# A change to a kernel

A Trainium2 kernel in raw Bass. Each change is traced through the code before it is run; then its result is given, and at the end why.

## The inputs

From the reference program:

~~~python
kernel_name = 'mk_vit_tower_cls_d1_tok_img512_r4_086c2f'
~~~

The reference program's inputs, by name, type and shape:

~~~text
x: float32 [64, 2, 104, 104]
cls_tok: float32 [1, 1, 128]
L0_tok_gamma: float32 [10, 104, 104]
L0_tok_beta: float32 [10, 104, 104]
L0_tok_W: float32 [128, 10, 8, 8]
L0_tok_b: float32 [128]
L0_attn_Wq: float32 [128, 128]
L0_attn_Wk: float32 [128, 128]
L0_attn_Wv: float32 [128, 128]
L0_attn_memory0: float32 [128, 128]
L0_ffn_W: float32 [7, 160, 160]
L0_ffn_b: float32 [7, 160]
~~~

## The kernel

This version passes the check below. Parts that the changes do not touch are left out, as marked.

~~~python
from contextlib import ExitStack
import concourse.bass as bass
from concourse import mybir
F32 = mybir.dt.float32
F32R = mybir.dt.float32r
ALU = mybir.AluOpType
ACT = mybir.ActivationFunctionType
AX = mybir.AxisListType
P = 128
B = 64
E = 128
S = 104
HALF = 4
N = S // (2 * HALF)
PATCHES = N * N
SHIFTS = 5
LR = 0.01
LN_EPS = 1e-5
TOK_EPS = 1e-7
PIXELS = 2 * SHIFTS * S * S
TILES = (PATCHES + 1) // 2
PER_GROUP = 4
GROUPS = (TILES + PER_GROUP - 1) // PER_GROUP
TOKENS = 2 * PER_GROUP
COLS = TOKENS * B
EARLY = 5
WARM = 14
EARLY_SHIFTS = 2
LEAD = 2
START = -LEAD * PER_GROUP
CONV_END = 71
ROW_SLOTS = 4
ROW = (N + N + 1) * B
RING = 2 * N
G_SLOTS = 10
VALUE_SLOTS = 8
STATE_SLOTS = 8
H_SLOTS = 5
H2_SLOTS = 4
OUT_SLOTS = 3
PRODUCTS = 3
TERM_ROWS = PRODUCTS * TOKENS * 2
STAT_CHUNKS = [(0, 16), (16, 16), (32, 20), (52, 16), (68, 16), (84, 8), (92, 12)]
STATS = [(0, 4, "mid", 3), (100, 4, "mid", 3), (0, 4, "edge", 2), (100, 4, "edge", 2),
         (4, 48, "edge", 3), (52, 48, "edge", 3)] + [(4 * q, 4, "mid", 5) for q in range(1, 25)]
WQ, WK, WV, MEM, IDENT, SAME, BIAS, OWN = range(8)
def tokens_of(g):
    return range(TOKENS * g, min(TOKENS * g + TOKENS, PATCHES))
def tiles_of(g):
    return range(PER_GROUP * g, min(PER_GROUP * g + PER_GROUP, TILES))
def pieces(g):
    cuts, out = [tokens_of(g)[0], tokens_of(g)[-1] + 1], []
    cuts[1:1] = [t for t in tokens_of(g)[1:] if t % RING == 0]
    for a, z in zip(cuts, cuts[1:]):
        mid = a + (z - a + 1) // 2 if z - a > 4 else z
        out += [(a, mid - a)] + ([(mid, z - mid)] if mid < z else [])
    return out
def conv_items(g):
    return [(g, s, a, n) for s in range(SHIFTS) for a, n in pieces(g)]
LATE_ITEMS = [item for g in range(EARLY - 1, GROUPS) for item in conv_items(g) if g >= EARLY or item[1] >= EARLY_SHIFTS]
LATE_COST = [n for _, _, _, n in LATE_ITEMS]
FIRST = (6, 3, 2, 1, 1, 1, 1, 1)
def late_item_step(i):
    if i < sum(FIRST):
        return START + next(k for k in range(len(FIRST)) if i < sum(FIRST[:k + 1]))
    return int(sum(LATE_COST[sum(FIRST):i]) / sum(LATE_COST[sum(FIRST):]) * CONV_END)
ITEM_STEPS = [late_item_step(i) for i in range(len(LATE_ITEMS))]
GROUP_STEP = {g: max(st for (gi, _, _, _), st in zip(LATE_ITEMS, ITEM_STEPS) if gi == g) for g in range(EARLY - 1, GROUPS)}
def last_group_of_row(r):
    return (N * r + N - 1) // TOKENS
TAIL = PER_GROUP * (GROUPS - 4)
BACK = 4
def sum_step(t):
    return t - t % PER_GROUP + 1 + t % PER_GROUP // 2
def add_step(g):
    return PER_GROUP * g + 2 * PER_GROUP - 1
def affine_step(g):
    return add_step(g) + 1 + PER_GROUP
def finish_step(t):
    return affine_step(t // PER_GROUP) + 1 + t % PER_GROUP
LAST = GROUPS - 2
LAST_TILES = range(PER_GROUP * LAST, TILES)
EARLY_ROWS = 4
BY_SCALAR = ((2, 4), (3, 4))
def pool_scales(r, s):
    return SHIFTS * (r - 1) + s + 1 - len([at for at in BY_SCALAR if at <= (r, s)])
FIRST_SCALES = (-7, -5, -4, -3, -2)
def scale_step(r, s):
    if r == EARLY_ROWS:
        return FIRST_SCALES[s]
    g = last_group_of_row(r - 2)
    steps = [st for (gi, si, _, _), st in zip(LATE_ITEMS, ITEM_STEPS) if gi == g and si == s]
    return 1 + max(steps)
LATE_SCALES = [(r, s, scale_step(r, s)) for r in range(EARLY_ROWS, N) for s in range(SHIFTS)]
def tower(nc, x_rows, x_windows, first_offsets, first_gamma, gamma, beta, weight, smalls, cls_tok, out, parked):
    with ExitStack() as ctx:
        def sb(name, shape, dtype=F32):
            return ctx.enter_context(nc.sbuf_tensor(name, shape, dtype))
        def pb(name):
            return ctx.enter_context(nc.psum_tensor(name, [P, 512], F32))
        def sem(name):
            return ctx.enter_context(nc.semaphore(name))
        images = sb("images", [P, S, S])
        rows = sb("rows", [P, ROW_SLOTS, 2 * N + 1, B])
        gam = sb("gam", [P, SHIFTS, PATCHES])
        gam_first = sb("gam_first", [P, SHIFTS, N])
        bet = sb("bet", [P, SHIFTS, PATCHES])
        wt = sb("wt", [P, SHIFTS, E])
        small = sb("small", [P, 8, E])
        scaled = sb("scaled", [P, SHIFTS, RING, B])
        g_t = sb("g_t", [P, G_SLOTS, COLS])
        g_high = sb("g_high", [P, 2, COLS], F32R)
# ... lines 113 to 117 left out
        terms = sb("terms", [P, GROUPS, E], F32R)
        term_parts = sb("term_parts", [P, 2, 2, 2, E], F32R)
# ... lines 120 to 122 left out
        zeros = sb("zeros", [P, E])
        ones = sb("ones", [P, E])
# ... lines 125 to 159 left out
        turn_ps = pb("turn")
# ... lines 161 to 164 left out
        second_ps = pb("second_ps")
# ... lines 166 to 178 left out
        first_offsets_in = sem("first_offsets_in")
        row_in = [sem(f"row_in{i}") for i in range(ROW_SLOTS)]
        images_in = [sem(f"images_in{i}") for i in range(len(STAT_CHUNKS))]
        terms_parked = sem("terms_parked")
        terms_in = sem("terms_in")
# ... lines 184 to 187 left out
        zeros_ready = sem("zeros_ready")
# ... lines 189 to 199 left out
        table_low_ready = sem("table_low_ready")
# ... lines 201 to 211 left out
        scaled_first = sem("scaled_first")
        scaled_rows = sem("scaled_rows")
        scaled_by_scalar = sem("scaled_by_scalar")
        conv_step = sem("conv_step")
        group_done = sem("group_done")
        g_ready = sem("g_ready")
        early_terms = sem("early_terms")
# ... lines 219 to 243 left out
        def tile_no(t):
            return t + 2
        def states_to(t):
            return 1 + 2 * (t + 1)
        def gain_of(t):
            return ln2_gain[:, ln2_col(t):ln2_col(t) + 1]
        def shift_of(t):
            return ln2_shift[:, ln2_col(t):ln2_col(t) + 1]
        def out_bank(g):
            return {LAST - 1: conv_ps[0], LAST: conv_ps[1], LAST + 1: vr_ps}.get(g, out_ps)
        def turn_bank(g):
            return turn_ps if g <= LAST else conv_ps[0]
        def vr_bank(t):
            return turn_ps if t >= TAIL + PER_GROUP and t % 2 else vr_ps
        def rho_of(t):
            return last_rstd[:, t - LAST_TILES[0]:t - LAST_TILES[0] + 1] if t in LAST_TILES else rstd[
                :, t // PER_GROUP, t % PER_GROUP:t % PER_GROUP + 1]
        def high_of(g):
            return last_high[:] if g > LAST else g_high[:, g % 2, 0:len(tiles_of(g)) * E]
        def low_of(g):
            return last_low[:] if g > LAST else g_low[:, g % 2, 0:len(tiles_of(g)) * E]
        def ln2_tiles(g):
            return LAST_TILES if g == LAST else tiles_of(g)
        def ln2_part(buf, g):
            return buf[:, g + BACK, PER_GROUP:PER_GROUP + len(ln2_tiles(g)) + (g == 0)]
        def banks_of(t):
            g = t // PER_GROUP
            if g == LAST - 1:
                return conv_ps[0], conv_ps[1]
            return (turn_ps, None) if g > LAST else (first_ps, second_ps)
        def ln2_col(t):
            return t if t < PER_GROUP else t + 1
        def ln2_cols(g):
            return ln2_col(ln2_tiles(g)[0]), ln2_col(ln2_tiles(g)[-1]) + (2 if g == 0 else 1)
        def wait_scaled(eng, s, a, n):
            last = (a + n - 1) // N
            if a // N == 0:
                eng.wait_ge(scaled_first, s + 1)
            if (last, s) in BY_SCALAR:
                eng.wait_ge(scaled_by_scalar, BY_SCALAR.index((last, s)) + 1)
            elif last > 0:
                eng.wait_ge(scaled_rows, pool_scales(last, s))
        def wait_group(eng, g):
            if g < EARLY:
                eng.wait_ge(g_whole, g + 1)
            else:
                eng.wait_ge(g_ready, g + 1)
        def tile_of(buf, slots, t):
            at = (t % PER_GROUP) * E
            return buf[t // PER_GROUP % slots][:, at:at + E]
        def scale_shift(eng, r, s):
            offsets = (r if s < 3 else r - 1) % ROW_SLOTS
            right = N + (s - 1) % 2
            window = rows[:, r % ROW_SLOTS, 0:N] if s == 0 else rows[:, offsets, right:right + N]
            gains = (gam_first[:, s] if r == 0 else gam[:, s, r * N:r * N + N]).unsqueeze(2).to_broadcast([P, N, B])
            at = r % 2 * N
            return eng.tensor_tensor(scaled[:, s, at:at + N], window, gains, ALU.mult)
        block = ctx.enter_context(nc.Block())
        @block.sync
        def _(sp):
            def load_row(r):
                if r >= ROW_SLOTS:
                    sp.wait_ge(scaled_rows, pool_scales(r - 3, SHIFTS - 1))
                    sp.wait_ge(scaled_by_scalar, len([at for at in BY_SCALAR if at[0] <= r - 3]))
                sp.dma_start(rows[:, r % ROW_SLOTS], x_windows[:, r]).then_inc(row_in[r % ROW_SLOTS], 16)
            def load_images(i):
                row, count = STAT_CHUNKS[i]
                sp.dma_start(images[:, row:row + count], x_rows[:, row:row + count]).then_inc(images_in[i], 16)
            def store(g):
                sp.wait_ge(result_ready, g + 1)
                count = len(tiles_of(g))
                block_of = result[g % OUT_SLOTS].rearrange("p (k e) -> p k e", e=E)
                for half in range(2):
                    sp.dma_start(out[:, bass.ds(1 + TOKENS * g + half, count, 2)],
                                 block_of[half * B:half * B + B, 0:count]).then_inc(stored[g % OUT_SLOTS], 16)
            sp.dma_start(gam_first[:], first_gamma).then_inc(first_gamma_in, 16)
            sp.dma_start(rows[:, 0, 0:N], x_windows[:, 0, 0:N]).then_inc(row_in[0], 16)
            sp.dma_start(wt[:], weight).then_inc(weight_in, 16)
            sp.dma_start(rows[:, 0, N:2 * N + 1], x_windows[:, 0, N:2 * N + 1]).then_inc(first_right_in, 16)
            sp.dma_start(rows[:, ROW_SLOTS - 1, N:2 * N + 1], first_offsets).then_inc(first_offsets_in, 16)
            sp.dma_start(gam[:], gamma).then_inc(gamma_in, 16)
            sp.dma_start(bet[:], beta).then_inc(beta_in, 16)
            sp.dma_start(small[:], smalls).then_inc(small_in, 16)
            load_row(1)
            load_images(0)
            load_images(1)
            load_images(2)
            load_row(2)
            load_images(3)
            load_images(4)
            sp.wait_ge(scaled_first, SHIFTS)
            load_row(3)
            load_images(5)
            load_images(6)
            sp.wait_ge(terms_zero, 1)
            sp.wait_ge(terms_parked, 32)
            full = PATCHES // TOKENS
            for prod, part in enumerate((0, 1, 0)):
                at, src = prod * 2 * TOKENS, parked[0:full * TOKENS, :, part].rearrange("(g j) k e -> (j k) g e", j=TOKENS)
                sp.dma_start(terms[at:at + 2 * TOKENS, 0:full].bitcast(F32), src).then_inc(terms_in, 16)
                sp.dma_start(terms[at:at + 2, full].bitcast(F32), parked[full * TOKENS, :, part]).then_inc(terms_in, 16)
            load_row(4)
            next_row = 5
            for t in range(START, TAIL):
                while next_row < N and (next_row - 3 < EARLY_ROWS or scale_step(next_row - 3, SHIFTS - 1) < t):
# ... lines 349 to 370 left out
        def _(pe):
            def conv(item):
# ... lines 373 to 379 left out
                if a + n == tokens_of(g)[-1] + 1:
                    last.then_inc(conv_step, 1)
                    if s == SHIFTS - 1 and g >= EARLY:
                        cols = len(tokens_of(g)) * B
                        pe.matmul(conv_ps[g % 2][:, 0:cols], terms[:, g], own_scales[:, 0:cols], start=False, stop=True,
                                  skip_group_check=True).then_inc(group_done, 1)
            def conv_shifts(g, a, z):
                for item in conv_items(g):
                    if a <= item[1] < z:
                        conv(item)
            def late_conv(t, half):
                share = [i for i, st in enumerate(ITEM_STEPS) if st == t]
                mid = (len(share) + 1) // 2
                for i in share[:mid] if half == 0 else share[mid:]:
                    conv(LATE_ITEMS[i])
            def early(g):
                if g > 0:
                    pe.wait_ge(g_whole, g)
                    pe.wait_ge(h_ready, g)
                pe.matmul(turn_ps[:, 0:COLS], terms[:, g], own_scales[:], start=True, stop=True).then_inc(early_terms, 1)
# ... lines 400 to 438 left out
            def step(t):
                g, i = t // PER_GROUP, t % PER_GROUP
                if t == START:
                    late_conv(t, 0)
                if i == 0 and g + LEAD < GROUPS:
                    turn(g + LEAD)
                if t > START:
                    late_conv(t, 0)
                if t + PER_GROUP >= 0:
                    vr(t + PER_GROUP)
                if i == 1 and g + LEAD + 1 < EARLY:
                    early(g + LEAD + 1)
                late_conv(t, 1)
                if i == 0 and g >= 0:
                    if g > 0:
                        pe.wait_ge(state_ready, states_to(t - 1))
                    products(g)
                    if g > 0:
                        pe.wait_ge(h2_ready, tile_no(t - PER_GROUP - 1))
                        reads(g - 1)
            def tail():
                g = TAIL // PER_GROUP
                turn(LAST)
                turn(LAST + 1)
                pe.wait_ge(state_ready, states_to(TAIL - 1))
                products(g)
                vr(TAIL + 4)
                pe.wait_ge(h_ready, LAST + 1)
                vr(TAIL + 5)
                pe.wait_ge(h2_ready, tile_no(TAIL - PER_GROUP - 1))
                reads(g - 1)
                vr(TAIL + 6)
                vr(TAIL + 7)
                pe.wait_ge(h_ready, GROUPS)
                products(g + 1)
                vr(TAIL + 8)
                vr(TAIL + 9)
                pe.wait_ge(h2_ready, tile_no(TAIL - 1))
                reads(g)
                vr(TAIL + 10)
                vr(TAIL + 11)
                vr(TAIL + 12)
                pe.wait_ge(state_ready, states_to(TAIL + 3))
                products(LAST)
                products(LAST + 1)
                pe.wait_ge(state_ready, states_to(TAIL + 7))
                reads(g + 1)
                reads(LAST)
                reads(LAST + 1)
# ... lines 488 to 493 left out
            pe.wait_ge(gamma_in, 16)
            pe.wait_ge(beta_in, 16)
            pe.wait_ge(ones_ready, 1)
            for blk, ps in enumerate((turn_ps, second_ps)):
                count = P if blk == 0 else PATCHES - P
                for kind, table in enumerate((bet, gam)):
                    for s in range(SHIFTS):
                        last = pe.matmul(ps[0:count, kind * E:kind * E + E], table[:, s, blk * P:blk * P + count],
                                         wt[:, s], start=(kind == 0 and s == 0), stop=(kind == 1 and s == SHIFTS - 1),
                                         skip_group_check=True)
                    if kind == 0:
                        pe.matmul(ps[0:count, 0:E], ones[:, 0:count], small[:, BIAS], start=False, stop=False,
                                  skip_group_check=True)
                last.then_inc(tables_done, 1)
            pe.wait_ge(centered, 3)
            pe.matmul(out_ps[:, 0:E], wk_c[:], wq_c[:], start=True, stop=True, skip_group_check=True)
# ... lines 510 to 513 left out
            pe.wait_ge(cls_t_ready, 1)
            pe.wait_ge(w_vr_ready, 2)
            pe.matmul(vr_ps[:, 0:2 * E], cls_t[:], w_vr[:], start=True, stop=True).then_inc(vr_done, 1)
            conv_shifts(2, 0, SHIFTS)
            pe.wait_ge(vr_ready, 1)
            pe.matmul(first_ps[:, 0:E], values[:, VALUE_SLOTS - 1, 0], values[:, VALUE_SLOTS - 1, 1], start=False,
                      stop=True, skip_group_check=True).then_inc(cls_state_done, 1)
            conv_shifts(3, 0, 4)
            pe.wait_ge(sums_ready, 2)
            pe.wait_ge(w_low_ready, 1)
            pe.matmul(out_ps[:, 2 * E:2 * E + 2], small[:, SAME], sums[:], start=True,
                      stop=True).then_inc(image_sums_done, 1)
            conv_shifts(3, 4, SHIFTS)
            conv_shifts(EARLY - 1, 0, EARLY_SHIFTS)
            pe.wait_ge(scale_cols_ready, 1)
            pe.matmul(out_ps[:, 0:B], scale_cols[:], small[:, IDENT, 0:B], start=True,
                      stop=True).then_inc(scale_rows_done, 1)
            pe.wait_ge(own_scales_ready, 1)
            pe.wait_ge(state_ready, 1)
            pe.matmul(out_ps[:, 0:E], cls_t[:], state[:, STATE_SLOTS - 1, 1], start=True,
                      stop=True).then_inc(out_done, 1)
            pe.wait_ge(terms_in, 16 * 2 * PRODUCTS)
            pe.wait_ge(table_low_ready, 2)
            early(0)
            for t in range(START, TAIL):
                step(t)
            tail()
        @block.scalar
        def _(act):
            def group_out(g):
                cols = len(tokens_of(g)) * B
                if g < EARLY:
                    act.wait_ge(conv_step, SHIFTS * (g + 1))
                else:
                    act.wait_ge(group_done, g - EARLY + 1)
                if g >= G_SLOTS:
                    act.wait_ge(out_done, tile_no(tiles_of(g - G_SLOTS)[-1]))
                act.copy(g_t[:, g % G_SLOTS, 0:cols], conv_ps[g % 2][:, 0:cols]).then_inc(g_ready, 1)
            def scale_here(r, s):
                act.wait_ge(row_in[r % ROW_SLOTS], 16)
                act.wait_ge(gamma_in, 16)
                act.wait_ge(conv_step, SHIFTS * last_group_of_row(r - 2) + s + 1)
                offsets = (r if s < 3 else r - 1) % ROW_SLOTS
                right = N + (s - 1) % 2
                for j in range(N):
                    last = act.activation(scaled[:, s, r % 2 * N + j], rows[:, offsets, right + j], ACT.Identity,
                                          scale=gam[:, s, r * N + j:r * N + j + 1])
                last.then_inc(scaled_by_scalar, 1)
            def high(g):
                wait_group(act, g)
                if 2 <= g <= LAST:
                    act.wait_ge(vr_done, tile_no(tiles_of(g - 2)[-1]))
                act.copy(high_of(g), g_t[:, g % G_SLOTS, 0:len(tiles_of(g)) * E]).then_inc(high_ready, 1)
# ... lines 567 to 585 left out
            def finish_next(t):
                last = finish(t)
                if t % PER_GROUP == PER_GROUP - 1:
                    last.then_inc(result_ready, 1)
            def finish_cls():
                act.wait_ge(ln2_affine_ready, 1)
                act.activation(cls_result[:], cls_h2[:], ACT.Identity, scale=ln2_gain[:, PER_GROUP:PER_GROUP + 1],
                               bias=ln2_shift[:, PER_GROUP:PER_GROUP + 1])
            def step(t):
                g, i = t // PER_GROUP, t % PER_GROUP
                if i == 0 and g + LEAD < GROUPS:
                    high(g + LEAD)
                if t < 0 and i == 0:
                    rows_out(g + LEAD)
                if t + PER_GROUP >= 0:
                    values_out(t + PER_GROUP)
                if t >= 0 and i == 0 and g + LEAD < GROUPS:
                    rows_out(g + LEAD)
                if t == finish_step(0):
                    finish_cls()
                for k in range(TILES):
                    if finish_step(k) == t:
                        finish_next(k)
                for done, st in GROUP_STEP.items():
                    if st == t:
                        group_out(done)
            def tail():
                rows_out(LAST)
                values_out(TAIL + 4)
                high(LAST)
                rows_out(LAST + 1)
                values_out(TAIL + 5)
                high(LAST + 1)
                values_out(TAIL + 6)
                values_out(TAIL + 7)
                for t in range(TAIL - 13, TAIL - 6):
                    finish_next(t)
                for t in LAST_TILES:
                    values_out(t)
                for t in range(TAIL - 6, LAST_TILES[0]):
                    finish_next(t)
                finish(TILES - 1).then_inc(result_ready, 1)
                act.wait_ge(stored[LAST % OUT_SLOTS], 32 * (LAST // OUT_SLOTS))
                finish(TILES - 2).then_inc(result_ready, 1)
                act.wait_ge(result_ready, LAST + 2)
                act.wait_ge(last_three_ready, 1)
                act.dma_start(out[:, bass.ds(2 + TOKENS * LAST, PER_GROUP, 2)],
                              result[LAST % OUT_SLOTS].rearrange("p (k e) -> p k e", e=E)[B:P]).then_inc(last_stored, 16)
            act.dma_start(cls_col[:], cls_tok.rearrange("(e o) -> e o", o=1)).then_inc(cls_in, 16)
            act.dma_start(cls_h[B:P], cls_tok.partition_broadcast(B)).then_inc(cls_in, 16)
            act.wait_ge(zeros_ready, 1)
            act.copy(terms[:], zeros[:].unsqueeze(1).to_broadcast([P, GROUPS, E])).then_inc(terms_zero, 1)
            act.wait_ge(cls_in, 32)
            act.wait_ge(cls_padded, 1)
            act.copy(cls_t[:, B:P], cls_col[:].to_broadcast([P, B])).then_inc(cls_t_ready, 1)
            act.wait_ge(small_in, 16)
            act.wait_ge(ones_ready, 1)
# ... lines 643 to 664 left out
            act.wait_ge(rho_ready, 1)
            act.activation(values[:, VALUE_SLOTS - 1].rearrange("p a e -> p (a e)"), vr_ps[:, 0:2 * E], ACT.Identity,
                           scale=cls_rho[:]).then_inc(vr_ready, 1)
            scale_here(2, 4)
            group_out(2)
            act.wait_ge(cls_state_done, 1)
            act.copy(state[:, STATE_SLOTS - 1, 1], first_ps[:, 0:E]).then_inc(state_ready, 1)
            group_out(3)
            act.wait_ge(image_power_ready, 1)
            act.copy(scale_cols[:, 0:TERM_ROWS].rearrange("p (r k) -> p r k", k=2),
                     moments[:, 5:7].unsqueeze(1).to_broadcast([P, TERM_ROWS // 2, 2])).then_inc(scale_cols_ready, 1)
            scale_here(3, 4)
            for t in range(START, TAIL):
                step(t)
            tail()
        @block.vector
        def _(dve):
            def whole(g):
                dve.wait_ge(early_terms, g + 1)
                dve.wait_ge(g_ready, g + 1)
                dve.tensor_tensor(g_t[:, g % G_SLOTS], turn_ps[:, 0:COLS], g_t[:, g % G_SLOTS],
                                  ALU.add).then_inc(g_whole, 1)
# ... lines 687 to 724 left out
            def ln2_stats_of(t):
                dve.wait_ge(h2_ready, tile_no(t))
                dve.bn_stats(ln2_stats[:, ln2_col(t)], tile_of(h2, H2_SLOTS, t)).then_inc(ln2_stats_ready, 1)
            def add_cls():
                dve.wait_ge(out_done, 1)
                dve.scalar_tensor_tensor(cls_h2[B:P], out_ps[B:P, 0:E], cls_rho[B:P], cls_h[B:P], ALU.mult,
                                         ALU.add).then_inc(h2_ready, 1)
            def cls_stats():
                dve.wait_ge(h2_ready, 1)
                dve.bn_stats(ln2_stats[:, PER_GROUP], cls_h2[:]).then_inc(ln2_stats_ready, 1)
            def group_stats(g):
                for t in tiles_of(g):
                    ln2_stats_of(t)
# ... lines 738 to 743 left out
            def ln2_variance(g):
                a, z = ln2_cols(g)
                dve.wait_ge(ln2_mv_ready, g + 1)
                dve.tensor_scalar(ln2_part(var, g), ln2_mv[:, a:z, 1], LN_EPS, None, ALU.add).then_inc(ln2_var_ready, 1)
# ... lines 748 to 756 left out
            def step(t):
                g, i = t // PER_GROUP, t % PER_GROUP
                ahead = g + LEAD
                fresh = [] if ahead >= GROUPS else list(tiles_of(ahead)[0:3] if i == 1 else tiles_of(ahead)[3:] if i == 2 else [])
                for k in range(TILES):
                    if sum_step(k) == t:
                        first_state(k)
                        if fresh:
                            ln1_stats_of(fresh.pop(0))
                        if k < TILES - 1:
                            second_state(k)
                        if fresh:
                            ln1_stats_of(fresh.pop(0))
                for k in fresh:
                    ln1_stats_of(k)
                if t == -3:
                    add_cls()
                if t == -2:
                    cls_stats()
                for k in range(GROUPS):
                    if add_step(k) == t - 1:
                        group_stats(k)
                for k in range(GROUPS):
                    if add_step(k) == t:
                        for m in tiles_of(k):
                            add_out(m)
                for k in range(GROUPS):
                    if add_step(k) == t - 1:
                        ln2_moments(k)
                        ln2_variance(k)
                if i == 2 and ahead < GROUPS:
                    ln1_moments(tiles_of(ahead))
                    ln1_variance(tiles_of(ahead), var[:, ahead, 0:PER_GROUP])
                if i == 2 and ahead + 1 < EARLY:
                    whole(ahead + 1)
                for k in range(GROUPS):
                    if affine_step(k) == t:
                        ln2_affine(k)
# ... lines 795 to 879 left out
            dve.memset(ones[:], 1.0)
            dve.memset(var[:], 1.0)
            dve.memset(unit, 1.0)
            dve.memset(powers[:, 10:11], LN_EPS)
            dve.memset(powers[:, 11:12], -1.0 / E).then_inc(ones_ready, 1)
            dve.wait_ge(first_gamma_in, 16)
            dve.wait_ge(row_in[0], 16)
            for s in range(SHIFTS):
                if s == 1:
                    dve.wait_ge(first_right_in, 16)
                if s == 3:
                    dve.wait_ge(first_offsets_in, 16)
                scale_shift(dve, 0, s).then_inc(scaled_first, 1)
            dve.wait_ge(small_in, 16)
            for i, w in enumerate((WQ, WK)):
                dve.bn_stats(w_stats[:, i], small[:, w]).then_inc(weight_stats_done, 1)
            dve.wait_ge(weight_stats_done, 2)
            for i in range(2):
# ... lines 898 to 903 left out
            dve.bn_aggr(ln1_mv[:, 0], ln1_stats[:, 0]).then_inc(ln1_mv_ready, 1)
            dve.wait_ge(ln1_mv_ready, 1)
            dve.tensor_scalar(cls_var[:], ln1_mv[:, 0, 1:2], LN_EPS, None, ALU.add).then_inc(ln1_var_ready, 1)
            for i, (row, count) in enumerate(STAT_CHUNKS):
                dve.wait_ge(images_in[i], 16)
                for j, (first, n, cols, _) in enumerate(STATS):
                    if row <= first + n - 1 < row + count:
# ... lines 911 to 954 left out
            dve.wait_ge(scale_parts_step, 2)
            dve.tensor_tensor(own_scales[:].rearrange("p (j b) -> p j b", b=B),
                              scale_rows.unsqueeze(1).to_broadcast([P, TOKENS, B]),
                              small[:, OWN, 0:TOKENS].unsqueeze(2).to_broadcast([P, TOKENS, B]),
                              ALU.mult).then_inc(own_scales_ready, 1)
            whole(0)
            for t in range(START, TAIL):
# ... lines 962 to 964 left out
        def _(pool):
# ... lines 966 to 971 left out
            def low(g):
                pool.wait_ge(high_ready, g + 1)
                pool.tensor_tensor(low_of(g), g_t[:, g % G_SLOTS, 0:len(tiles_of(g)) * E], high_of(g),
                                   ALU.subtract).then_inc(low_ready, 1)
# ... lines 976 to 982 left out
            def ln2_power(g):
                pool.wait_ge(ln2_var_ready, g + 1)
                pool.tensor_tensor(ln2_part(rstd, g), ln2_part(var, g), powers[:, 0:len(ln2_tiles(g))],
                                   ALU.pow).then_inc(ln2_rstd_ready, 1)
            def step(t):
                g, i = t // PER_GROUP, t % PER_GROUP
                if i == 0 and g + LEAD < GROUPS:
                    low(g + LEAD)
                if i == 3 and g + LEAD < GROUPS:
                    power(g + LEAD)
                for r, s, st in LATE_SCALES:
                    if st == t:
                        scale(r, s)
            def tail():
                ln2_power(LAST - 4)
                low(LAST)
                low(LAST + 1)
                pool.wait_ge(ln1_var_ready, LAST + 2)
                pool.tensor_tensor(last_rstd[:], last_var[:], powers[:, 0:PER_GROUP + 1], ALU.pow).then_inc(rho_ready, 1)
                for g in range(LAST - 3, LAST + 1):
                    ln2_power(g)
            pool.memset(powers[:, 0:9], -0.5)
            pool.memset(powers[:, 9:10], 0.5).then_inc(consts_ready, 1)
            for a, z in ((0, 2), (2, 4), (4, 6), (6, len(STATS))):
                _, n_rows, cols, w = STATS[a]
                count = n_rows * (S - 2 * HALF if cols == "mid" else 2 * HALF)
                pool.memset(stat_w[:, 0, 2 * a:2 * z], float(w * count // 2))
                last = pool.memset(stat_w[:, 1, 2 * a:2 * z], float(w))
            last.then_inc(consts_ready, 1)
            pool.wait_ge(gamma_in, 16)
            for r in range(1, EARLY_ROWS):
                for s in range(SHIFTS):
                    if r == 2 and s == 0:
                        pool.wait_ge(consts_ready, 2)
                        pool.wait_ge(ln1_var_ready, 1)
                        pool.tensor_tensor(cls_rho[:], cls_var[:], powers[:, 0:1], ALU.pow).then_inc(rho_ready, 1)
                    if r == EARLY_ROWS - 1 and s == 2:
                        pool.wait_ge(image_var_ready, 1)
                        pool.tensor_tensor(moments[:, 4:6], moments[:, 3:4].to_broadcast([P, 2]), powers[:, 8:10],
                                           ALU.pow).then_inc(image_power_ready, 1)
# ... lines 1023 to 1027 left out
def kernel(x, cls_tok, L0_tok_gamma, L0_tok_beta, L0_tok_W, L0_tok_b, L0_attn_Wq, L0_attn_Wk, L0_attn_Wv,
# ... lines 1029 to 1032 left out
    def windows(a):
        m = a.shape[0]
        a = a.reshape(m, 2, N, 2, HALF, N, 2, HALF)
        return a.transpose(3, 6, 1, 4, 7, 0, 2, 5).reshape(P, m, N, N)
    x, gamma, beta, w = (np.asarray(a) for a in (x, L0_tok_gamma, L0_tok_beta, L0_tok_W))
    patches = windows(x).transpose(0, 2, 3, 1)
    offsets = np.zeros((P, N + 1, N + 1, B), np.float32)
    for a in range(2):
        for b in range(2):
            q, src = 32 * (2 * a + b), 32 * (2 * (1 - a) + (1 - b))
            offsets[q:q + 32, 1 - a:1 - a + N, 1 - b:1 - b + N] = patches[src:src + 32]
    smalls = np.zeros((P, 8, E), np.float32)
    smalls[:, WQ], smalls[:, WK] = np.asarray(L0_attn_Wq), np.asarray(L0_attn_Wk)
    smalls[:, WV], smalls[:, MEM] = np.asarray(L0_attn_Wv).T, np.asarray(L0_attn_memory0).T
    smalls[:, IDENT] = np.eye(P)
    smalls[:, SAME] = np.kron(np.eye(B), np.ones((2, 1)))[:, list(range(B)) * 2]
    smalls[0, BIAS] = np.asarray(L0_tok_b)
    smalls[0:TERM_ROWS, OWN, 0:TOKENS] = np.tile(np.repeat(np.eye(TOKENS), 2, axis=0), (PRODUCTS, 1))
    arrays = {
        "x_rows": x.reshape(P, S, S),
        "x_windows": np.concatenate([patches, offsets[:, 1:]], axis=2),
        "first_offsets": offsets[:, 0],
        "first_gamma": windows(gamma.reshape(SHIFTS, 2, S, S))[:, :, 0],
        "gamma": windows(gamma.reshape(SHIFTS, 2, S, S)).reshape(P, SHIFTS, PATCHES),
        "beta": windows(beta.reshape(SHIFTS, 2, S, S)).reshape(P, SHIFTS, PATCHES),
        "weight": w.reshape(E, SHIFTS, 2, 2, HALF, 2, HALF).transpose(3, 5, 2, 4, 6, 1, 0).reshape(P, SHIFTS, E),
        "smalls": smalls,
        "cls_tok": np.asarray(cls_tok).reshape(E),
    }
    nc = bacc.Bacc("TRN2", target_bir_lowering=False, num_devices=1)
    in_map, args = {}, []
    for name, a in arrays.items():
        in_map[name] = np.ascontiguousarray(a)
        args.append(nc.dram_tensor(name, in_map[name].shape, F32, kind="ExternalInput").ap())
    args.append(nc.dram_tensor("out", (B, PATCHES + 1, E), F32, kind="ExternalOutput").ap())
    args.append(nc.dram_tensor("parked", (PATCHES, 2, 2, E), F32, kind="Internal").ap())
# ... lines 1069 to 1071 left out
~~~

## The check

Each version is built for the chip and then run in the instruction-level simulator with its race detector on. The run must end, and the outputs must be finite and agree with the reference within bounds. A version can fail by a data race, a semaphore race, a deadlock, NaN or inf, wrong values, a read of memory that it has not written, or a refusal by the build. The simulator fills memory that was never written with NaN and refuses most reads of bytes that still belong to an earlier tile.

## Change 1, to the kernel above

~~~diff
--- before.py
+++ after.py
@@ -25,7 +25,6 @@
 COLS = TOKENS * B
 EARLY = 5
 WARM = 14
-EARLY_SHIFTS = 2
 LEAD = 2
 START = -LEAD * PER_GROUP
 CONV_END = 71
@@ -40,10 +39,10 @@
 OUT_SLOTS = 3
 PRODUCTS = 3
 TERM_ROWS = PRODUCTS * TOKENS * 2
-STAT_CHUNKS = [(0, 16), (16, 16), (32, 20), (52, 16), (68, 16), (84, 8), (92, 12)]
+STAT_CHUNKS = [(0, 16), (16, 16), (32, 20), (52, 16), (68, 16), (84, 12), (96, 8)]
 STATS = [(0, 4, "mid", 3), (100, 4, "mid", 3), (0, 4, "edge", 2), (100, 4, "edge", 2),
-         (4, 48, "edge", 3), (52, 48, "edge", 3)] + [(4 * q, 4, "mid", 5) for q in range(1, 25)]
-WQ, WK, WV, MEM, IDENT, SAME, BIAS, OWN = range(8)
+         (4, 48, "edge", 3), (52, 44, "edge", 3), (96, 4, "edge", 3)] + [(4 * q, 4, "mid", 5) for q in range(1, 25)]
+WQ, WK, WV, MEM, IDENT, SAME = range(6)
 def tokens_of(g):
     return range(TOKENS * g, min(TOKENS * g + TOKENS, PATCHES))
 def tiles_of(g):
@@ -57,15 +56,15 @@
     return out
 def conv_items(g):
     return [(g, s, a, n) for s in range(SHIFTS) for a, n in pieces(g)]
-LATE_ITEMS = [item for g in range(EARLY - 1, GROUPS) for item in conv_items(g) if g >= EARLY or item[1] >= EARLY_SHIFTS]
+LATE_ITEMS = [item for g in range(EARLY, GROUPS) for item in conv_items(g)]
 LATE_COST = [n for _, _, _, n in LATE_ITEMS]
-FIRST = (6, 3, 2, 1, 1, 1, 1, 1)
+FIRST = (2, 2, 1, 1, 1, 1, 1, 1)
 def late_item_step(i):
     if i < sum(FIRST):
         return START + next(k for k in range(len(FIRST)) if i < sum(FIRST[:k + 1]))
     return int(sum(LATE_COST[sum(FIRST):i]) / sum(LATE_COST[sum(FIRST):]) * CONV_END)
 ITEM_STEPS = [late_item_step(i) for i in range(len(LATE_ITEMS))]
-GROUP_STEP = {g: max(st for (gi, _, _, _), st in zip(LATE_ITEMS, ITEM_STEPS) if gi == g) for g in range(EARLY - 1, GROUPS)}
+GROUP_STEP = {g: max(st for (gi, _, _, _), st in zip(LATE_ITEMS, ITEM_STEPS) if gi == g) for g in range(EARLY, GROUPS)}
 def last_group_of_row(r):
     return (N * r + N - 1) // TOKENS
 TAIL = PER_GROUP * (GROUPS - 4)
@@ -81,7 +80,9 @@
 LAST = GROUPS - 2
 LAST_TILES = range(PER_GROUP * LAST, TILES)
 EARLY_ROWS = 4
-BY_SCALAR = ((2, 4), (3, 4))
+BY_SCALAR = ((2, 4),)
+EARLY_TOKENS = TOKENS * EARLY
+CORNER = 3 * N
 def pool_scales(r, s):
     return SHIFTS * (r - 1) + s + 1 - len([at for at in BY_SCALAR if at <= (r, s)])
 FIRST_SCALES = (-7, -5, -4, -3, -2)
@@ -92,7 +93,8 @@
     steps = [st for (gi, si, _, _), st in zip(LATE_ITEMS, ITEM_STEPS) if gi == g and si == s]
     return 1 + max(steps)
 LATE_SCALES = [(r, s, scale_step(r, s)) for r in range(EARLY_ROWS, N) for s in range(SHIFTS)]
-def tower(nc, x_rows, x_windows, first_offsets, first_gamma, gamma, beta, weight, smalls, cls_tok, out, parked):
+def tower(nc, x_rows, x_windows, first_offsets, first_gamma, gamma, beta, weight, smalls, bias, owners, cls_tok,
+          out, parked):
     with ExitStack() as ctx:
         def sb(name, shape, dtype=F32):
             return ctx.enter_context(nc.sbuf_tensor(name, shape, dtype))
@@ -106,7 +108,10 @@
         gam_first = sb("gam_first", [P, SHIFTS, N])
         bet = sb("bet", [P, SHIFTS, PATCHES])
         wt = sb("wt", [P, SHIFTS, E])
-        small = sb("small", [P, 8, E])
+        small = sb("small", [P, 6, E])
+        own = sb("own", [P, TOKENS])
+        bias_row = sb("bias_row", [P, E])
+        picks = sb("picks", [EARLY_TOKENS, EARLY, 2, 2, TERM_ROWS], F32R)
         scaled = sb("scaled", [P, SHIFTS, RING, B])
         g_t = sb("g_t", [P, G_SLOTS, COLS])
         g_high = sb("g_high", [P, 2, COLS], F32R)
@@ -212,6 +217,13 @@
         scaled_first = sem("scaled_first")
         scaled_rows = sem("scaled_rows")
         scaled_by_scalar = sem("scaled_by_scalar")
+        corner_scaled = sem("corner_scaled")
+        owners_in = sem("owners_in")
+        offsets_zero = sem("offsets_zero")
+        owners_zero = sem("owners_zero")
+        picks_ready = sem("picks_ready")
+        picked = sem("picked")
+        early_rows_ready = sem("early_rows_ready")
         conv_step = sem("conv_step")
         group_done = sem("group_done")
         g_ready = sem("g_ready")
@@ -279,6 +291,9 @@
             last = (a + n - 1) // N
             if a // N == 0:
                 eng.wait_ge(scaled_first, s + 1)
+            if a + n - 1 == CORNER:
+                eng.wait_ge(corner_scaled, s + 1)
+                last -= 1
             if (last, s) in BY_SCALAR:
                 eng.wait_ge(scaled_by_scalar, BY_SCALAR.index((last, s)) + 1)
             elif last > 0:
@@ -295,9 +310,11 @@
             offsets = (r if s < 3 else r - 1) % ROW_SLOTS
             right = N + (s - 1) % 2
             window = rows[:, r % ROW_SLOTS, 0:N] if s == 0 else rows[:, offsets, right:right + N]
-            gains = (gam_first[:, s] if r == 0 else gam[:, s, r * N:r * N + N]).unsqueeze(2).to_broadcast([P, N, B])
+            skip = 1 if r * N == CORNER else 0
+            gains = gam_first[:, s] if r == 0 else gam[:, s, r * N + skip:r * N + N]
             at = r % 2 * N
-            return eng.tensor_tensor(scaled[:, s, at:at + N], window, gains, ALU.mult)
+            return eng.tensor_tensor(scaled[:, s, at + skip:at + N], window[:, skip:N],
+                                     gains.unsqueeze(2).to_broadcast([P, N - skip, B]), ALU.mult)
         block = ctx.enter_context(nc.Block())
         @block.sync
         def _(sp):
@@ -305,6 +322,8 @@
                 if r >= ROW_SLOTS:
                     sp.wait_ge(scaled_rows, pool_scales(r - 3, SHIFTS - 1))
                     sp.wait_ge(scaled_by_scalar, len([at for at in BY_SCALAR if at[0] <= r - 3]))
+                    if r - 3 >= CORNER // N:
+                        sp.wait_ge(corner_scaled, SHIFTS)
                 sp.dma_start(rows[:, r % ROW_SLOTS], x_windows[:, r]).then_inc(row_in[r % ROW_SLOTS], 16)
             def load_images(i):
                 row, count = STAT_CHUNKS[i]
@@ -320,7 +339,7 @@
             sp.dma_start(rows[:, 0, 0:N], x_windows[:, 0, 0:N]).then_inc(row_in[0], 16)
             sp.dma_start(wt[:], weight).then_inc(weight_in, 16)
             sp.dma_start(rows[:, 0, N:2 * N + 1], x_windows[:, 0, N:2 * N + 1]).then_inc(first_right_in, 16)
-            sp.dma_start(rows[:, ROW_SLOTS - 1, N:2 * N + 1], first_offsets).then_inc(first_offsets_in, 16)
+            sp.dma_start(rows[B:P, ROW_SLOTS - 1, N:2 * N + 1], first_offsets).then_inc(first_offsets_in, 16)
             sp.dma_start(gam[:], gamma).then_inc(gamma_in, 16)
             sp.dma_start(bet[:], beta).then_inc(beta_in, 16)
             sp.dma_start(small[:], smalls).then_inc(small_in, 16)
@@ -331,18 +350,18 @@
             load_row(2)
             load_images(3)
             load_images(4)
+            load_images(5)
+            load_images(6)
             sp.wait_ge(scaled_first, SHIFTS)
             load_row(3)
-            load_images(5)
-            load_images(6)
+            load_row(4)
             sp.wait_ge(terms_zero, 1)
             sp.wait_ge(terms_parked, 32)
             full = PATCHES // TOKENS
             for prod, part in enumerate((0, 1, 0)):
-                at, src = prod * 2 * TOKENS, parked[0:full * TOKENS, :, part].rearrange("(g j) k e -> (j k) g e", j=TOKENS)
-                sp.dma_start(terms[at:at + 2 * TOKENS, 0:full].bitcast(F32), src).then_inc(terms_in, 16)
+                at, src = prod * 2 * TOKENS, parked[EARLY_TOKENS:full * TOKENS, :, part].rearrange("(g j) k e -> (j k) g e", j=TOKENS)
+                sp.dma_start(terms[at:at + 2 * TOKENS, EARLY:full].bitcast(F32), src).then_inc(terms_in, 16)
                 sp.dma_start(terms[at:at + 2, full].bitcast(F32), parked[full * TOKENS, :, part]).then_inc(terms_in, 16)
-            load_row(4)
             next_row = 5
             for t in range(START, TAIL):
                 while next_row < N and (next_row - 3 < EARLY_ROWS or scale_step(next_row - 3, SHIFTS - 1) < t):
@@ -380,6 +399,7 @@
                 if a + n == tokens_of(g)[-1] + 1:
                     last.then_inc(conv_step, 1)
                     if s == SHIFTS - 1 and g >= EARLY:
+                        pe.wait_ge(terms_in, 16 * 2 * PRODUCTS)
                         cols = len(tokens_of(g)) * B
                         pe.matmul(conv_ps[g % 2][:, 0:cols], terms[:, g], own_scales[:, 0:cols], start=False, stop=True,
                                   skip_group_check=True).then_inc(group_done, 1)
@@ -494,6 +514,7 @@
             pe.wait_ge(gamma_in, 16)
             pe.wait_ge(beta_in, 16)
             pe.wait_ge(ones_ready, 1)
+            pe.wait_ge(owners_in, 32)
             for blk, ps in enumerate((turn_ps, second_ps)):
                 count = P if blk == 0 else PATCHES - P
                 for kind, table in enumerate((bet, gam)):
@@ -502,7 +523,7 @@
                                          wt[:, s], start=(kind == 0 and s == 0), stop=(kind == 1 and s == SHIFTS - 1),
                                          skip_group_check=True)
                     if kind == 0:
-                        pe.matmul(ps[0:count, 0:E], ones[:, 0:count], small[:, BIAS], start=False, stop=False,
+                        pe.matmul(ps[0:count, 0:E], ones[:, 0:count], bias_row[:], start=False, stop=False,
                                   skip_group_check=True)
                 last.then_inc(tables_done, 1)
             pe.wait_ge(centered, 3)
@@ -514,6 +535,16 @@
             pe.wait_ge(cls_t_ready, 1)
             pe.wait_ge(w_vr_ready, 2)
             pe.matmul(vr_ps[:, 0:2 * E], cls_t[:], w_vr[:], start=True, stop=True).then_inc(vr_done, 1)
+            pe.wait_ge(table_low_ready, 2)
+            pe.wait_ge(picks_ready, 2)
+            for g in range(EARLY):
+                to = turn_ps[0:TERM_ROWS, g * E:g * E + E] if g < PER_GROUP else second_ps[0:TERM_ROWS, 0:E]
+                for kind in range(2):
+                    for part in range(2):
+                        last = pe.matmul(to, picks[:, g, kind, part],
+                                         term_parts[0:EARLY_TOKENS, 0, kind, part], start=(kind == 0 and part == 0),
+                                         stop=(kind == 1 and part == 1), skip_group_check=True)
+            last.then_inc(picked, 1)
             conv_shifts(2, 0, SHIFTS)
             pe.wait_ge(vr_ready, 1)
             pe.matmul(first_ps[:, 0:E], values[:, VALUE_SLOTS - 1, 0], values[:, VALUE_SLOTS - 1, 1], start=False,
@@ -524,17 +555,18 @@
             pe.matmul(out_ps[:, 2 * E:2 * E + 2], small[:, SAME], sums[:], start=True,
                       stop=True).then_inc(image_sums_done, 1)
             conv_shifts(3, 4, SHIFTS)
-            conv_shifts(EARLY - 1, 0, EARLY_SHIFTS)
+            conv_shifts(EARLY - 1, 0, 2)
             pe.wait_ge(scale_cols_ready, 1)
             pe.matmul(out_ps[:, 0:B], scale_cols[:], small[:, IDENT, 0:B], start=True,
                       stop=True).then_inc(scale_rows_done, 1)
+            conv_shifts(EARLY - 1, 2, 4)
             pe.wait_ge(own_scales_ready, 1)
+            pe.wait_ge(early_rows_ready, 1)
+            early(0)
+            conv_shifts(EARLY - 1, 4, SHIFTS)
             pe.wait_ge(state_ready, 1)
             pe.matmul(out_ps[:, 0:E], cls_t[:], state[:, STATE_SLOTS - 1, 1], start=True,
                       stop=True).then_inc(out_done, 1)
-            pe.wait_ge(terms_in, 16 * 2 * PRODUCTS)
-            pe.wait_ge(table_low_ready, 2)
-            early(0)
             for t in range(START, TAIL):
                 step(t)
             tail()
@@ -549,15 +581,17 @@
                 if g >= G_SLOTS:
                     act.wait_ge(out_done, tile_no(tiles_of(g - G_SLOTS)[-1]))
                 act.copy(g_t[:, g % G_SLOTS, 0:cols], conv_ps[g % 2][:, 0:cols]).then_inc(g_ready, 1)
+            def scale_token(t, s):
+                r, j = t // N, t % N
+                window = rows[:, r % ROW_SLOTS, j] if s == 0 else rows[
+                    :, (r if s < 3 else r - 1) % ROW_SLOTS, N + (s - 1) % 2 + j]
+                return act.activation(scaled[:, s, t % RING], window, ACT.Identity, scale=gam[:, s, t:t + 1])
             def scale_here(r, s):
                 act.wait_ge(row_in[r % ROW_SLOTS], 16)
                 act.wait_ge(gamma_in, 16)
                 act.wait_ge(conv_step, SHIFTS * last_group_of_row(r - 2) + s + 1)
-                offsets = (r if s < 3 else r - 1) % ROW_SLOTS
-                right = N + (s - 1) % 2
                 for j in range(N):
-                    last = act.activation(scaled[:, s, r % 2 * N + j], rows[:, offsets, right + j], ACT.Identity,
-                                          scale=gam[:, s, r * N + j:r * N + j + 1])
+                    last = scale_token(r * N + j, s)
                 last.then_inc(scaled_by_scalar, 1)
             def high(g):
                 wait_group(act, g)
@@ -633,6 +667,9 @@
                               result[LAST % OUT_SLOTS].rearrange("p (k e) -> p k e", e=E)[B:P]).then_inc(last_stored, 16)
             act.dma_start(cls_col[:], cls_tok.rearrange("(e o) -> e o", o=1)).then_inc(cls_in, 16)
             act.dma_start(cls_h[B:P], cls_tok.partition_broadcast(B)).then_inc(cls_in, 16)
+            act.wait_ge(owners_zero, 1)
+            act.dma_start(own[0:TERM_ROWS], owners).then_inc(owners_in, 16)
+            act.dma_start(bias_row[0:1], bias.unsqueeze(0)).then_inc(owners_in, 16)
             act.wait_ge(zeros_ready, 1)
             act.copy(terms[:], zeros[:].unsqueeze(1).to_broadcast([P, GROUPS, E])).then_inc(terms_zero, 1)
             act.wait_ge(cls_in, 32)
@@ -665,15 +702,22 @@
             act.wait_ge(rho_ready, 1)
             act.activation(values[:, VALUE_SLOTS - 1].rearrange("p a e -> p (a e)"), vr_ps[:, 0:2 * E], ACT.Identity,
                            scale=cls_rho[:]).then_inc(vr_ready, 1)
+            act.wait_ge(picked, 1)
+            act.copy(terms[0:TERM_ROWS, 0:PER_GROUP], turn_ps[0:TERM_ROWS].rearrange("p (g e) -> p g e", e=E))
+            act.copy(terms[0:TERM_ROWS, PER_GROUP], second_ps[0:TERM_ROWS, 0:E]).then_inc(early_rows_ready, 1)
             scale_here(2, 4)
             group_out(2)
             act.wait_ge(cls_state_done, 1)
             act.copy(state[:, STATE_SLOTS - 1, 1], first_ps[:, 0:E]).then_inc(state_ready, 1)
+            act.wait_ge(row_in[CORNER // N], 16)
+            for s in range(SHIFTS):
+                act.wait_ge(conv_step, SHIFTS * last_group_of_row(0) + s + 1)
+                scale_token(CORNER, s).then_inc(corner_scaled, 1)
             group_out(3)
             act.wait_ge(image_power_ready, 1)
             act.copy(scale_cols[:, 0:TERM_ROWS].rearrange("p (r k) -> p r k", k=2),
                      moments[:, 5:7].unsqueeze(1).to_broadcast([P, TERM_ROWS // 2, 2])).then_inc(scale_cols_ready, 1)
-            scale_here(3, 4)
+            group_out(4)
             for t in range(START, TAIL):
                 step(t)
             tail()
@@ -880,8 +924,14 @@
             dve.memset(ones[:], 1.0)
             dve.memset(var[:], 1.0)
             dve.memset(unit, 1.0)
+            dve.memset(own[:], 0.0)
+            dve.memset(bias_row[:], 0.0).then_inc(owners_zero, 1)
             dve.memset(powers[:, 10:11], LN_EPS)
             dve.memset(powers[:, 11:12], -1.0 / E).then_inc(ones_ready, 1)
+            dve.wait_ge(zeros_ready, 1)
+            dve.tensor_copy(picks[:].rearrange("p g k a r -> p (g k a) r"), zeros[0:EARLY_TOKENS, 0:TERM_ROWS].unsqueeze(
+                1).to_broadcast([EARLY_TOKENS, 4 * EARLY, TERM_ROWS])).then_inc(picks_ready, 1)
+            dve.memset(rows[0:B, ROW_SLOTS - 1, N:2 * N + 1], 0.0).then_inc(offsets_zero, 1)
             dve.wait_ge(first_gamma_in, 16)
             dve.wait_ge(row_in[0], 16)
             for s in range(SHIFTS):
@@ -889,6 +939,7 @@
                     dve.wait_ge(first_right_in, 16)
                 if s == 3:
                     dve.wait_ge(first_offsets_in, 16)
+                    dve.wait_ge(offsets_zero, 1)
                 scale_shift(dve, 0, s).then_inc(scaled_first, 1)
             dve.wait_ge(small_in, 16)
             for i, w in enumerate((WQ, WK)):
@@ -904,6 +955,13 @@
             dve.bn_aggr(ln1_mv[:, 0], ln1_stats[:, 0]).then_inc(ln1_mv_ready, 1)
             dve.wait_ge(ln1_mv_ready, 1)
             dve.tensor_scalar(cls_var[:], ln1_mv[:, 0, 1:2], LN_EPS, None, ALU.add).then_inc(ln1_var_ready, 1)
+            dve.wait_ge(picks_ready, 1)
+            for kind in range(2):
+                for prod, part in enumerate((0, 1, 0)):
+                    at = prod * 2 * TOKENS + kind
+                    last = dve.tensor_copy(picks[:, :, kind, part, at:at + 2 * TOKENS - 1:2],
+                                           small[0:EARLY_TOKENS, IDENT, 0:EARLY_TOKENS].rearrange("p (g j) -> p g j", j=TOKENS))
+            last.then_inc(picks_ready, 1)
             for i, (row, count) in enumerate(STAT_CHUNKS):
                 dve.wait_ge(images_in[i], 16)
                 for j, (first, n, cols, _) in enumerate(STATS):
@@ -955,7 +1013,7 @@
             dve.wait_ge(scale_parts_step, 2)
             dve.tensor_tensor(own_scales[:].rearrange("p (j b) -> p j b", b=B),
                               scale_rows.unsqueeze(1).to_broadcast([P, TOKENS, B]),
-                              small[:, OWN, 0:TOKENS].unsqueeze(2).to_broadcast([P, TOKENS, B]),
+                              own[:].unsqueeze(2).to_broadcast([P, TOKENS, B]),
                               ALU.mult).then_inc(own_scales_ready, 1)
             whole(0)
             for t in range(START, TAIL):
@@ -1003,7 +1061,7 @@
                     ln2_power(g)
             pool.memset(powers[:, 0:9], -0.5)
             pool.memset(powers[:, 9:10], 0.5).then_inc(consts_ready, 1)
-            for a, z in ((0, 2), (2, 4), (4, 6), (6, len(STATS))):
+            for a, z in ((0, 2), (2, 4), (4, 5), (5, 6), (6, 7), (7, len(STATS))):
                 _, n_rows, cols, w = STATS[a]
                 count = n_rows * (S - 2 * HALF if cols == "mid" else 2 * HALF)
                 pool.memset(stat_w[:, 0, 2 * a:2 * z], float(w * count // 2))
@@ -1016,7 +1074,7 @@
                         pool.wait_ge(consts_ready, 2)
                         pool.wait_ge(ln1_var_ready, 1)
                         pool.tensor_tensor(cls_rho[:], cls_var[:], powers[:, 0:1], ALU.pow).then_inc(rho_ready, 1)
-                    if r == EARLY_ROWS - 1 and s == 2:
+                    if r == EARLY_ROWS - 1 and s == 1:
                         pool.wait_ge(image_var_ready, 1)
                         pool.tensor_tensor(moments[:, 4:6], moments[:, 3:4].to_broadcast([P, 2]), powers[:, 8:10],
                                            ALU.pow).then_inc(image_power_ready, 1)
@@ -1041,22 +1099,22 @@
         for b in range(2):
             q, src = 32 * (2 * a + b), 32 * (2 * (1 - a) + (1 - b))
             offsets[q:q + 32, 1 - a:1 - a + N, 1 - b:1 - b + N] = patches[src:src + 32]
-    smalls = np.zeros((P, 8, E), np.float32)
+    smalls = np.zeros((P, 6, E), np.float32)
     smalls[:, WQ], smalls[:, WK] = np.asarray(L0_attn_Wq), np.asarray(L0_attn_Wk)
     smalls[:, WV], smalls[:, MEM] = np.asarray(L0_attn_Wv).T, np.asarray(L0_attn_memory0).T
     smalls[:, IDENT] = np.eye(P)
     smalls[:, SAME] = np.kron(np.eye(B), np.ones((2, 1)))[:, list(range(B)) * 2]
-    smalls[0, BIAS] = np.asarray(L0_tok_b)
-    smalls[0:TERM_ROWS, OWN, 0:TOKENS] = np.tile(np.repeat(np.eye(TOKENS), 2, axis=0), (PRODUCTS, 1))
     arrays = {
         "x_rows": x.reshape(P, S, S),
         "x_windows": np.concatenate([patches, offsets[:, 1:]], axis=2),
-        "first_offsets": offsets[:, 0],
+        "first_offsets": offsets[B:, 0],
         "first_gamma": windows(gamma.reshape(SHIFTS, 2, S, S))[:, :, 0],
         "gamma": windows(gamma.reshape(SHIFTS, 2, S, S)).reshape(P, SHIFTS, PATCHES),
         "beta": windows(beta.reshape(SHIFTS, 2, S, S)).reshape(P, SHIFTS, PATCHES),
         "weight": w.reshape(E, SHIFTS, 2, 2, HALF, 2, HALF).transpose(3, 5, 2, 4, 6, 1, 0).reshape(P, SHIFTS, E),
         "smalls": smalls,
+        "bias": np.asarray(L0_tok_b).reshape(E),
+        "owners": np.tile(np.repeat(np.eye(TOKENS, dtype=np.float32), 2, axis=0), (PRODUCTS, 1)),
         "cls_tok": np.asarray(cls_tok).reshape(E),
     }
     nc = bacc.Bacc("TRN2", target_bir_lowering=False, num_devices=1)
~~~

### Trace

1. The diff in order:
   - `EARLY_SHIFTS` goes. `STAT_CHUNKS`, `STATS` (30 to 31 entries), the `small` layout, `LATE_ITEMS`, `FIRST` and `GROUP_STEP` change.
   - `BY_SCALAR` loses (3,4). `EARLY_TOKENS` = 40 and `CORNER` = 39 are new.
   - New buffers are `own`, `bias_row` and `picks`; seven semaphores are added.
   - `wait_scaled`, `scale_shift` and `load_row` treat token 39 apart.
   - SP: `first_offsets` fills only 64 partitions, load_images(5) and (6) and load_row(4) move up, and the `terms` DMAs cover groups 5 and up.
   - PE: `terms_in` wait inside `conv`, pick matmuls into `turn_ps`/`second_ps`, `early(0)` moved up, all of group 4 before the loop.
   - Scalar: two DMAs, copies into `terms`, corner scales, `group_out(4)`.
   - Vector: memsets and `picks` fills. Pool: weight memsets, image power one shift earlier. Host: arrays.

2. Constants: N=13, PATCHES=169, TILES=85, GROUPS=22, LAST=20, TAIL=72, TERM_ROWS=48. Group 4 holds tokens 32..39, so token 39 is the only row 3 token in it.

3. Statistics. Edge rows 4..51, 52..95 and 96..99 partition the old range. Entry (52,44) ends at 95, inside chunk (84,12); entry (96,4) ends at 99, inside (96,8). Memset ranges (4,5), (5,6), (6,7) give counts 384, 352 and 32, and (7,31) the mid ones. The weights agree. The sizes of the `stat_w` and statistics buffers are left out.

4. Corner write. Slot 39 % 26 = 13 last held token 13, in group 1. The wait is `conv_step` >= 5*1+s+1, which is shift s of group 1, so the old token has been consumed. For s of 3 and 4 the read is of rows slot 2; Scalar already waited `row_in[2]` in `scale_here(2, 4)`. Slot 3 is covered by `row_in[3]` >= 16; its next increment, row 7, is held by `corner_scaled` >= 5. Row 6 overwrites slot 2 and also waits for it. Pool writes slots 14..25 only, so the writes are disjoint.

5. Reader of the corner. Pieces of group 4 are (32,4) and (36,4). The second has a+n-1 = 39, waits `corner_scaled` >= s+1, then row 2: `pool_scales(2,s)` or the scalar semaphore. Group 5 piece (40,4) waits `pool_scales(3,s)`, 11 to 15 less one. Closed.

6. Row 0 offsets. On partitions 0..63 the host array has a=0, so its offset row 0 is zero. Vector's memset writes rows[0:64, 3, 13:27]; shift 3 waits `offsets_zero` and `first_offsets_in`. load_row(3) waits `scaled_first` 5. Row 4 enters slot 0 after `scaled_first` 5 and `pool_scales(1,4)` = 5, which covers row 1's reads of slot 0.

7. Pick arithmetic. `at` = prod*16+kind, and at:at+15:2 gives 8 rows; the largest is 33..47. Value: picks[p,g,kind,part,at+2j] = I[p,8g+j]. The result row is prod*16+2j+kind, the order that the `(j k)` DMA gave. Each row gets a nonzero product from one kind and one part. The layout of `term_parts` beyond its shape is filled in left-out lines; the parked array's kind-then-part order agrees.

8. PSUM flags. Each g opens with start and closes before the next opens, so a later clear of the bank's bits takes no partial sum. By the Trainium skill's PSUM page, the clear leaves data alone. Output columns g*128 for g<4 fill one 512-column bank; g=4 goes to `second_ps`. Do table readers still use these banks? `table_low_ready` >= 2 gates them, as it gated `early(0)` before; the low parts of both blocks are then finished. That code is left out.

9. Copies to `terms`. Shapes [48,4,128] and [48,128] match. The earlier zero copy hits the same bytes on Scalar. Is that write ordered? PE waited `cls_t_ready`, raised by a later Scalar copy; PE then raises `picked`, which Scalar waits on. The skill's tensor/PSUM text gives Scalar a strict FIFO, so the chain closes. `early(0)` waits `early_rows_ready` before reading and before overwriting `turn_ps`.

10. Late `terms`. parked[40:168] is 128 tokens, 16 groups, into terms[.., 5:21]. Six DMAs make 96, and `conv` waits exactly 96. These columns do not meet columns 0..4.

11. `own` and `bias_row`. Vector zeroes, raises `owners_zero`; Scalar then loads [48,8] and [1,128]; PE waits for 32. Vector reads `own` with no direct wait, but its scales depend on PE work such as `scale_rows_done`, after PE's `owners_in` wait. The intervening Vector lines are left out, though `image_power_ready` and the scale rows can only come through PE. Argument order matches the array order.

12. Deadlock in the prologue. PE picks need `picks_ready` 2, filled by Vector before images. Scalar then does `scale_here(2,4)` on `conv_step` 10, `group_out(2)` on 15, corner scales, `group_out(3)` on 20, and `scale_cols`. PE needs corner 1 and 2 for group 4's first shifts, which come before `scale_cols`. Pool reaches image power after (3,0), which waits `conv_step` 16; PE reaches 16 before the image sums. `early(0)` needs `own_scales`, none of which needs group 4's last shift. No cycle in the printed lines. A `table_low_ready` producer placed behind convolution 2 would break this, but it is unseen.

13. Schedule. Group 5 has 10 items, all at -8..-1, so GROUP_STEP[5] = -1. Then 605 cost units over 71 steps: group 6 ends at step 4, 7 at 8, 10 at 23, 19 at 65, 20 at 69. Scalar's `high(g)` is at 4g-8: 16, 20, 32, 68, and 72 in the tail. Every copy precedes its use. Group 8 starts at 9 and needs row 5, whose scales end at step 5. Row 4's scales at -7..-2 wait for group 4, finished before the loop. Bank reuse: group 6 needs `group_out(4)`, before the loop.

14. Space. `picks` 3840, `own` 32, `bias_row` 512, less 1024 gives +3360 bytes per partition. Printed buffers reach about 162 KB; the rest is left out and some names look like aliases, so the total cannot be formed. Operands: `picks` and `term_parts` are both F32R, producers write F32R, and GpSimd touches no PSUM in the new lines.

15. Forecast: no fault was found. The riskiest new access is the corner write over token 13's slot, closed by `act.wait_ge(conv_step, SHIFTS * last_group_of_row(0) + s + 1)`. Remaining doubt lies in SBUF space and in unseen producers. A pass is expected.

Verdict before the run: it passes the check (chance of passing: 77 in 100).

### Result

The version passed the check. It also gave the right result on a Trainium2 chip.

## Why change 1 passed

A near version failed with a data race:

~~~text
RaceCondition: Single-core race (core 0)
READ(rows) without proper synchronization with prior op WRITE(rows) which is DVE instruction #14, but this READ is only synchronized with DVE instructions through #1.
Prior Instruction I-2553 : DVE Memset out=[dt.float32@rows_set+6016:[[6912, 64], [1, 896]]] mode=Const constant=0 
Current Instruction I-2561 : DVE TensorTensor wait:S[first_offsets_in]>=16 out=[dt.float32@scaled_set+4992:[[8320, 128], [1, 832]]] in=[dt.float32@rows_set+6016:[[6912, 128], [1, 832]], dt.float32@gam_first_set+39:[[65, 128], [1, 13], [0, 64]]] op=AluOpType.mult  update:S[scaled_first]++1
~~~

From that version to this one:

~~~diff
--- before.py
+++ after.py
@@ -220,4 +220,5 @@
         corner_scaled = sem("corner_scaled")
         owners_in = sem("owners_in")
+        offsets_zero = sem("offsets_zero")
         owners_zero = sem("owners_zero")
         picks_ready = sem("picks_ready")
@@ -931,5 +932,5 @@
             dve.tensor_copy(picks[:].rearrange("p g k a r -> p (g k a) r"), zeros[0:EARLY_TOKENS, 0:TERM_ROWS].unsqueeze(
                 1).to_broadcast([EARLY_TOKENS, 4 * EARLY, TERM_ROWS])).then_inc(picks_ready, 1)
-            dve.memset(rows[0:B, ROW_SLOTS - 1, N:2 * N + 1], 0.0)
+            dve.memset(rows[0:B, ROW_SLOTS - 1, N:2 * N + 1], 0.0).then_inc(offsets_zero, 1)
             dve.wait_ge(first_gamma_in, 16)
             dve.wait_ge(row_in[0], 16)
@@ -939,4 +940,5 @@
                 if s == 3:
                     dve.wait_ge(first_offsets_in, 16)
+                    dve.wait_ge(offsets_zero, 1)
                 scale_shift(dve, 0, s).then_inc(scaled_first, 1)
             dve.wait_ge(small_in, 16)
~~~

The easiest place to break is the split fill of row slot 3. The `first_offsets` DMA now writes only partitions 64..127. Vector zeroes the other half with `dve.memset(rows[0:B, ROW_SLOTS - 1, N:2 * N + 1], 0.0)`, and shift 3 of row 0 reads all 128 partitions at columns 13:26. `first_offsets_in` speaks only for the DMA half.

The near version had no increment on the memset. The checker named I-2553, 64 partitions by 896 elements, against I-2561, 128 by 832. I-2561 waited on `first_offsets_in` and was synchronized with Vector only through instruction #1, while the memset is #14. Here `.then_inc(offsets_zero, 1)` and `dve.wait_ge(offsets_zero, 1)` order the pair.

The deciding rule comes from the message: the checker does not take program order on one engine as ordering a write before a read. The Trainium skill's VectorE page agrees that the DRAIN does not make a same-engine read-after-write safe. It also measured that one intervening Vector op removes the stale read. Shifts 0 to 2 stand between here, so wrong data from the near version on a chip is unlikely (not run).

Before the change a single DMA filled all 128 partitions, and `first_offsets_in` covered every byte.

The trace in hindsight. The forecast was right. Step 6 decided it: it named the memset on partitions 0..63 and that shift 3 waits for both `offsets_zero` and `first_offsets_in`, though it gave no same-engine rule. Steps 3, 7, 8, 11, 12 and 14 rested partly on left-out lines: the statistics buffers, `term_parts`, the table readers, the scale chain, Pool's `scale` and the space total. The pass settles that the build finds space, that the prologue does not deadlock and that the checker finds no race there. Step 15 ranked the corner write as riskiest, while the known near failure lay in the offsets fill.

To carry over. When a change splits one DMA fill into a smaller DMA plus a memset on the engine that later reads the buffer, check that the reader is behind a wait that covers each part, the same-engine memset included (for the memset, a wait or an explicit drain).
